# A change to a kernel

A Trainium2 kernel in raw Bass. Each change is traced through the code before it is run; then its result is given, and at the end why.

## The inputs

From the reference program:

~~~python
kernel_name = 'mk_xattn_ffn_d1_seqx_r8_773ff0'
~~~

The reference program's inputs, by name, type and shape:

~~~text
x: float32 [8, 128, 128]
ctx_1024: float32 [8, 128, 128]
L0_xattn_Wq: float32 [128, 128]
L0_xattn_bq: float32 [128]
L0_xattn_Wk: float32 [128, 128]
L0_xattn_bk: float32 [128]
L0_xattn_Wv: float32 [128, 128]
L0_xattn_bv: float32 [128]
L0_xattn_Wo: float32 [128, 128]
L0_xattn_bo: float32 [128]
L0_ffn_ln_gamma: float32 [128]
L0_ffn_ln_beta: float32 [128]
L0_ffn_gate_w: float32 [8, 128]
L0_ffn_w1: float32 [8, 256, 128]
L0_ffn_w2: float32 [8, 128, 256]
~~~

## The kernel

This version passes the check below. Parts that the changes do not touch are left out, as marked.

~~~python
from contextlib import ExitStack
import concourse.bass as bass
from concourse import mybir
F32 = mybir.dt.float32
F32R = mybir.dt.float32r
BF16 = mybir.dt.bfloat16
I32 = mybir.dt.int32
ALU = mybir.AluOpType
ACT = mybir.ActivationFunctionType
AX_X = mybir.AxisListType.X
P = 128
B, S, D = 8, 128, 128
H, DK = 16, 8
G = H // 2
E, F = 8, 256
FH = F // P
EPS = 1e-5
SEGS = 6
K_SEG_PART = (0, 1, 2, 0, 1, 0)
Q_SEG_PART = (0, 0, 0, 1, 1, 2)
VW = DK + 1
WIN = 128
VCOLS = H * VW + WIN - VW
HALF = 4
CH = 2
UNITS = E * CH
def build(nc, x, ctxT, pack_k, pack_v, row, w1T, w2T, ones, out):
    with ExitStack() as ctx:
        def sb(name, shape, dt=F32):
            return ctx.enter_context(nc.sbuf_tensor(name, shape, dt))
        def sem(name):
            return ctx.enter_context(nc.semaphore(name))
# ... lines 33 to 36 left out
        bk_sb, bq_sb, gam_sb, bet_sb = (pk[:, 3 * D + i:3 * D + i + 1] for i in range(4))
# ... lines 38 to 44 left out
        ones_mat = sb("ones_mat", [P, P])
# ... lines 46 to 52 left out
        k_part = sb("k_part", [P, 3, B * S], BF16)
        q_part = sb("q_part", [P, 3, B * S], BF16)
        rest = sb("rest", [P, 4, HALF * S])
        k_res = sb("k_res", [P, G, B, S], BF16)
        q_res = sb("q_res", [P, G, B, S], BF16)
        v_res = sb("v_res", [P, B, VCOLS])
        k_st = [sb(f"k_st{u}", [P, G, S], BF16) for u in range(2)]
        q_st = [sb(f"q_st{u}", [P, G, S], BF16) for u in range(2)]
# ... lines 61 to 72 left out
        xf_T = sb("xf_T", [P, B * S])
        stats3 = sb("stats3", [P, B, 6])
        mv3 = sb("mv3", [P, B, 2])
        rs3 = sb("rs3", [P, 2, B])
        xf_hi = sb("xf_hi", [P, B * S], F32R)
        xf_lo = sb("xf_lo", [P, B * S], F32R)
        gb = sb("gb", [P, 2, E])
        lg = sb("lg", [P, 4, B, E])
        lmax, lsum, lrec = sb("lmax", [P, B]), sb("lsum", [P, B]), sb("lrec", [P, B])
        pr = sb("pr", [P, B, E])
        rk = sb("rk", [P, 2, B, E, E])
# ... lines 84 to 91 left out
        ps = ctx.enter_context(nc.psum_tensor("ps", [P, 8, 512], F32))
        ps_s = ps[:, 0:2, :].rearrange("p j (g n) -> p j g n", n=S)
        ps_t = ps[:, 2:4, :].rearrange("p j (g n) -> p j g n", n=S)
        ps_o = [ps[:, 4 + h, :] for h in range(2)]
        ps_a, ps_b = ps[:, 6, :], ps[:, 7, :]
        ps_nm = ps_a[0:4 * G, 0:S // 2].bitcast(BF16)
        ps_xT = ps_a[:, 128:256]
        ps_oT, ps_op = ps_b[:, 0:128], ps_b[:, 128:256]
        ps_lg = ps_b[:, 256:256 + B * E]
        ps_gs = ps_b[:, 384:384 + 2 * E]
        in_x = [sem(f"in_x{h}") for h in range(2)]
        in_ctx = [sem(f"in_ctx{h}") for h in range(2)]
        in_pk, in_pv, in_rw = sem("in_pk"), sem("in_pv"), sem("in_rw")
        in_kones = sem("in_kones")
        filled_c, filled_k, filled_q, filled_v, filled_1 = sem("filled_c"), sem("filled_k"), sem("filled_q"), sem("filled_v"), sem("filled_1")
# ... lines 107 to 115 left out
        stack_k = [sem(f"stack_k{h}") for h in range(2)]
        stack_q = [sem(f"stack_q{h}") for h in range(2)]
        vproj_done, v_done = sem("vproj_done"), sem("v_done")
        v_in = [sem(f"v_in{u}") for u in range(2)]
        kst_done, qst_done = sem("kst_done"), sem("qst_done")
        row_in = [sem(f"row_in{u}") for u in range(2)]
        s_done, max_done, nmh_done, nm_done, nmT_done, nmT_sb = (
            sem(n) for n in ("s_done", "max_done", "nmh_done", "nm_done", "nmT_done", "nmT_sb"))
        t_done, p_done, av_done, rden_done, on_done = (
            sem(n) for n in ("t_done", "p_done", "av_done", "rden_done", "on_done"))
        oT_done, oT_sb, op_done, x1_done, st2_done, mv2_done, rstd2_done, xf_done, st3_done = (
            sem(n) for n in ("oT_done", "oT_sb", "op_done", "x1_done", "st2_done", "mv2_done", "rstd2_done",
                             "xf_done", "st3_done"))
        xT_done, xT_sb, xhi_done, xlo_done, xb_done = sem("xT_done"), sem("xT_sb"), sem("xhi_done"), sem("xlo_done"), sem("xb_done")
        gb_done = sem("gb_done")
        mv3_done, rstd3_done, lg_mm, gate_step, lexp_done, comb_done = (
            sem(n) for n in ("mv3_done", "rstd3_done", "lg_mm", "gate_step", "lexp_done", "comb_done"))
# ... lines 133 to 139 left out
        def after(eng, s, n):
            if not isinstance(n, int) or n > 0:
                eng.wait_ge(s, n)
        def both(t, c):
            return 2 * t + c
        def attention_steps(step):
            def run(eng):
                for c in range(2):
                    step(0, c, c)
                with eng.Fori(1, B // 2 - 1) as t:
                    for c in range(2):
                        step(t, c, 2 + c)
                for c in range(2):
                    step(B // 2 - 1, c, B - 2 + c)
            return run
        @block.sync
        def _(sp):
# ... lines 157 to 167 left out
            def segments(part, res, seg_part, h, hi, rst, lo, fill, done):
                for want, (s_ready) in ((0, hi), (1, rst), (2, lo)):
                    for s in range(SEGS):
                        if seg_part[s] == want:
                            sp.wait_ge(s_ready, 1)
                            sp.wait_ge(fill, 1 + h)
                            dst = res[s:P:DK, :, HALF * h:HALF * (h + 1), :].rearrange("p g b n -> p g (b n)")
                            src = part[:, want, HALF * S * h:HALF * S * (h + 1)]
                            sp.dma_start(dst, src).then_inc(done, 16)
            segments(k_part, k_res, K_SEG_PART, 0, hi_done[0], mid_done[0], lo_done[0], filled_k, stack_k[0])
            segments(q_part, q_res, Q_SEG_PART, 0, hi_done[1], mid_done[1], lo_done[1], filled_q, stack_q[0])
            def load_v(t, c):
                u = c % 2
                after(sp, av_done, 2 * both(t, c) - 2)
                sp.dma_start(v_st[u][:, :], v_res[:, both(t, c), :]).then_inc(v_in[u], 16)
            def rows(t, c):
                u = c % 2
                sp.wait_ge(nmT_sb, both(t, c) + 1)
                for j in range(2):
                    sp.dma_start(q_st[u][64 * j + 6:64 * j + 8, :, :],
                                 nm_T[u][2 * G * j:2 * G * (j + 1), :]).then_inc(row_in[u], 16)
            def weights_load(t, u):
                e = 2 * t + u
                after(sp, w1l_done, e - 1)
                sp.dma_start(w1_raw[u][:, :], w1T[e, :, :]).then_inc(w1_in[u], 16)
                after(sp, f2_done, CH * (e - 1))
                sp.dma_start(w2_sb[u][:, :, :], w2T[e, :, :, :]).then_inc(w2_in[u], 16)
            sp.wait_ge(v_done, 1)
            load_v(0, 0)
            load_v(0, 1)
            segments(k_part, k_res, K_SEG_PART, 1, hi_done[2], mid_done[2], lo_done[2], filled_k, stack_k[1])
            rows(0, 0)
            segments(q_part, q_res, Q_SEG_PART, 1, hi_done[3], mid_done[3], lo_done[3], filled_q, stack_q[1])
            sp.wait_ge(v_done, 2)
            for u in range(2):
                weights_load(0, u)
            def step(t, c, b):
                if b + 1 < B:
                    rows(t, c + 1)
                if b + 2 < B:
                    load_v(t, c + 2)
            attention_steps(step)(sp)
            with sp.Fori(1, E // 2) as t:
                for u in range(2):
# ... lines 212 to 218 left out
        def _(pool):
            steps = [0]
            def chained(ins, t=None):
                steps[0] += 1
                ins.then_inc(pool_step, 1)
                pool.wait_ge(pool_step, steps[0])
# ... lines 225 to 228 left out
            def inv_root(w, var, count):
                n = w.shape[2]
                count(nc.gpsimd.tensor_tensor(w[:, 0, :], var, consts[:, 0, 0:n], ALU.add))
                return nc.gpsimd.tensor_tensor(w[:, 1, :], w[:, 0, :], consts[:, 1, 0:n], ALU.pow)
            def half1(w, h):
                return w[:, :, HALF * h:HALF * (h + 1)]
            def root1(h):
                pool.wait_ge(mv1_done, HALF * (h + 1))
                inv_root(half1(rs1, h), mv1[:, HALF * h:HALF * (h + 1), 1], chained).then_inc(rstd1_done, 1)
# ... lines 238 to 254 left out
            def root2(t, c):
                u = c % 2
                b = both(t, c)
                pool.wait_ge(mv2_done, b + 1)
                k = [0]
                def count(ins):
                    k[0] += 1
                    ins.then_inc(pool_step, 1)
                    pool.wait_ge(pool_step, b * CHAIN2 + (base + k[0]))
                after(pool, xf_done, b - 1)
                count(inv_root(rs2[u], mv2[u][:, 1:2], count))
                count(nc.gpsimd.tensor_tensor(rs2[u][:, 2, :], mv2[u][:, 0:1], consts[:, 2, 0:1], ALU.mult))
                nc.gpsimd.tensor_tensor(rs2[u][:, 3, :], rs2[u][:, 2, :], rs2[u][:, 1, :], ALU.mult)\
                    .then_inc(rstd2_done, 1)
                assert k[0] == CHAIN2, k[0]
            def x_lo(t, c):
                b = both(t, c)
                pool.wait_ge(xT_sb, b + 1)
                nc.gpsimd.tensor_tensor(xf_lo[:, bass.ds(b * S, S)], xf_T[:, bass.ds(b * S, S)], xf_hi[:, bass.ds(b * S, S)],
                                        ALU.subtract).then_inc(xlo_done, 1)
# ... lines 275 to 277 left out
                for c in range(2):
                    x_lo(t, c - 2)
                    root2(t, c)
            for c in range(2):
                x_lo(B // 2 - 1, c)
            steps[0] = base + B * CHAIN2
            pool.wait_ge(mv3_done, B)
            inv_root(rs3, mv3[:, :, 1], chained).then_inc(rstd3_done, 1)
        @block.scalar
        def _(act):
            def hi_part(n, bank, bias, part, h):
                act.wait_ge(proj_done[n], 1)
                nc.scalar.activation(part[:, 0, HALF * S * h:HALF * S * (h + 1)], ps[:, bank, :], ACT.Identity,
                                     bias=bias).then_inc(hi_done[n], 1)
            def mid_part(n, part, h):
                act.wait_ge(rest_done[n], 1)
                nc.scalar.activation(part[:, 1, HALF * S * h:HALF * S * (h + 1)], rest[:, n, :],
                                     ACT.Identity).then_inc(mid_done[n], 1)
            def xnT_copy(h):
                act.wait_ge(xnT_done, h + 1)
                nc.scalar.activation(xn_T[:, HALF * S * h:HALF * S * (h + 1)], ps[:, 1 + 4 * h, :],
                                     ACT.Identity).then_inc(xnT_sb, 1)
            act.wait_ge(filled_c, 1)
            nc.scalar.activation(warm[:, :], consts[:, 0, 0:1], ACT.Exp).then_inc(warm_done, 1)
            act.wait_ge(in_pk, 16)
            hi_part(0, 0, bk_sb, k_part, 0)
            mid_part(0, k_part, 0)
            xnT_copy(0)
            hi_part(1, 2, bq_sb, q_part, 0)
            hi_part(2, 4, bk_sb, k_part, 1)
            mid_part(1, q_part, 0)
            mid_part(2, k_part, 1)
            xnT_copy(1)
            def exps(t, c, h):
                b = both(t, c)
                act.wait_ge(t_done, 2 * b + h + 1)
                after(act, av_done, 2 * b + h - 1)
                nc.scalar.activation(prob[h][:, :, :, :], ps_t, ACT.Exp, scale=float(DK) ** -0.5)\
                    .then_inc(p_done, 1)
            def second_norm(t, c):
                b = both(t, c)
                act.wait_ge(rstd2_done, b + 1)
                nc.scalar.activation(xf[c % 2][:, :], x_all[:, b, :], ACT.Identity, scale=rs2[c % 2][:, 1, :],
                                     bias=rs2[c % 2][:, 3, :]).then_inc(xf_done, 1)
            def rows_out(t, c):
                b = both(t, c)
                act.wait_ge(nmT_done, b + 1)
                after(act, row_in[c % 2], 32 * (t + c // 2))
                nc.scalar.activation(nm_T[c % 2][:, :], ps_nm, ACT.Identity).then_inc(nmT_sb, 1)
            def oT_copy(t, c):
                b = both(t, c)
                act.wait_ge(oT_done, b + 1)
                nc.scalar.activation(o_T[c % 2][:, :], ps_oT, ACT.Identity).then_inc(oT_sb, 1)
            def x_T(t, c):
                b = both(t, c)
                act.wait_ge(xT_done, b + 1)
                nc.scalar.activation(xf_hi[:, bass.ds(b * S, S)], ps_xT, ACT.Identity).then_inc(xhi_done, 1)
                nc.scalar.activation(xf_T[:, bass.ds(b * S, S)], ps_xT, ACT.Identity).then_inc(xT_sb, 1)
            def k_copy(t, c, b):
                if b % HALF == 0:
                    act.wait_ge(stack_k[b // HALF], 16 * SEGS)
                if b == 0:
                    act.wait_ge(in_kones, 32)
                after(act, t_done, 2 * both(t, c) - 2)
                nc.scalar.activation(k_st[c % 2][:, :, :], k_res[:, :, both(t, c), :], ACT.Identity)\
                    .then_inc(kst_done, 1)
            k_copy(0, 0, 0)
            k_copy(0, 1, 1)
            rows_out(0, 0)
            hi_part(3, 5, bq_sb, q_part, 1)
            mid_part(3, q_part, 1)
            act.wait_ge(stack_k[1], 16 * SEGS)
            def step(t, c, b):
                exps(t, c, 0)
                if b >= 2:
                    second_norm(t, c - 2)
                if b + 1 < B:
                    rows_out(t, c + 1)
                if b >= 1:
                    oT_copy(t, c - 1)
                exps(t, c, 1)
                if b + 2 < B:
                    k_copy(t, c + 2, 1)
                if b >= 2:
                    x_T(t, c - 2)
            attention_steps(step)(act)
            last = B // 2 - 1
            second_norm(last, 0)
            oT_copy(last, 1)
            x_T(last, 0)
            second_norm(last, 1)
            x_T(last, 1)
            act.wait_ge(gate_step, 7)
            nc.scalar.activation(pr[:, :, :], lg[:, 0, :, :], ACT.Exp).then_inc(lexp_done, 1)
            def gelu(t, n):
                k = 4 * t + n
                act.wait_ge(f1_done, k + 1)
                after(act, f2_done, k - 1)
                nc.scalar.activation(h_sb[n % 2][:, :, :], ps[:, 2 * (n % 2):2 * (n % 2) + 2, :], ACT.Gelu)\
                    .then_inc(gelu_done, 1)
            for n in range(4):
                gelu(0, n)
            with act.Fori(1, E // 2) as t:
                for n in range(4):
                    gelu(t, n)
        @block.vector
        def _(dve):
            nc.vector.memset(k_res[:, :, 0:HALF, :].bitcast(I32), 0).then_inc(filled_k, 1)
            def stats(h):
                dve.wait_ge(in_x[h], 16)
                for b in range(HALF * h, HALF * (h + 1)):
                    nc.vector.bn_stats(stats1[:, b, :], x_all[:, b, :]).then_inc(st1_done, 1)
                for b in range(HALF * h, HALF * (h + 1)):
                    dve.wait_ge(st1_done, b + 1)
                    nc.vector.bn_aggr(mv1[:, b, :], stats1[:, b, :]).then_inc(mv1_done, 1)
            def normal(h):
                dve.wait_ge(rstd1_done, h + 1)
                for b in range(HALF * h, HALF * (h + 1)):
                    nc.vector.tensor_scalar(xn[:, b, :], x_all[:, b, :], mv1[:, b, 0:1], rs1[:, 1, b:b + 1],
                                            ALU.subtract, ALU.mult).then_inc(xn_done, 1)
            def parts(n, bank, bias, part, h):
                dve.wait_ge(hi_done[n], 1)
                a = slice(HALF * S * h, HALF * S * (h + 1))
                nc.vector.scalar_tensor_tensor(out=rest[:, n, :], in0=ps[:, bank, :], scalar=bias,
                                               in1=part[:, 0, a], op0=ALU.add, op1=ALU.subtract)\
                    .then_inc(rest_done[n], 1)
                dve.wait_ge(mid_done[n], 1)
                nc.vector.tensor_tensor(part[:, 2, a], rest[:, n, :], part[:, 1, a], ALU.subtract)\
                    .then_inc(lo_done[n], 1)
            def values(h):
                dve.wait_ge(vproj_done, h + 1)
                dve.wait_ge(filled_v, h + 1)
                dve.wait_ge(in_rw, 16)
                nc.vector.tensor_tensor(
                    v_res[:, HALF * h:HALF * (h + 1), 0:H * VW].rearrange("p b (h e) -> p b h e", e=VW)[:, :, :, 0:DK],
                    ps[:, 3 + 4 * h, :].rearrange("p (b h d) -> p b h d", b=HALF, d=DK),
                    bv_sb.rearrange("p (o h d) -> p o h d", o=1, d=DK).broadcast_to([P, HALF, H, DK]),
                    ALU.add).then_inc(v_done, 1)
            def q_copy(t, c):
                after(dve, t_done, 2 * both(t, c) - 2)
                nc.vector.tensor_copy(q_st[c % 2][:, :, :], q_res[:, :, both(t, c), :]).then_inc(qst_done, 1)
            stats(0)
            normal(0)
            parts(0, 0, bk_sb, k_part, 0)
            stats(1)
            parts(1, 2, bq_sb, q_part, 0)
            values(0)
            normal(1)
            parts(2, 4, bk_sb, k_part, 1)
            dve.wait_ge(in_pk, 16)
            nc.vector.tensor_copy(id_bf[:, :], id_sb).then_inc(id_ready, 1)
            dve.wait_ge(stack_q[0], 16 * SEGS)
            q_copy(0, 0)
            q_copy(0, 1)
            nc.vector.tensor_scalar(gb[:, 0, :], gate_sb, gam_sb, None, ALU.mult).then_inc(gb_done, 1)
            nc.vector.tensor_scalar(gb[:, 1, :], gate_sb, bet_sb, None, ALU.mult).then_inc(gb_done, 1)
            def maxima(t, c, h):
                b = both(t, c)
                dve.wait_ge(s_done, 2 * b + h + 1)
                after(dve, nm_done, b - 1)
                nc.vector.tensor_reduce(mx[c % 2][:, :, 4 * h:4 * h + 4], ps_s, AX_X, ALU.max)\
                    .then_inc(max_done, 1)
            def minus(t, c):
                b = both(t, c)
                u = c % 2
                dve.wait_ge(max_done, 2 * b + 2)
                after(dve, nmT_done, b - 1)
                nc.vector.tensor_scalar(nm[u][:, :, 0, :], mx[u][:, :, :], -1.0, None, ALU.mult).then_inc(nmh_done, 1)
                dve.wait_ge(nmh_done, b + 1)
                nc.vector.scalar_tensor_tensor(out=nm[u][:, :, 1, :], in0=mx[u][:, :, :], scalar=-1.0,
                                               in1=nm[u][:, :, 0, :], op0=ALU.mult, op1=ALU.subtract)\
                    .then_inc(nm_done, 1)
            def norm(t, c):
                b = both(t, c)
                dve.wait_ge(av_done, 2 * b + 2)
                acc = ps[:, 4:6, 0:8 * VW].rearrange("p a (h e) -> p a h e", e=VW)
                after(dve, on_done, b)
                nc.vector.reciprocal(rden[:, :, :], acc[:, :, :, DK]).then_inc(rden_done, 1)
                dve.wait_ge(rden_done, b + 1)
                nc.vector.tensor_tensor(
                    o_n[c % 2][:, :].rearrange("p (a h d) -> p a h d", a=2, d=DK), acc[:, :, :, 0:DK],
                    rden[:, :, :].rearrange("p a (h o) -> p a h o", o=1).broadcast_to([P, 2, H // 2, DK]), ALU.mult)\
                    .then_inc(on_done, 1)
            def residual(t, c):
                b = both(t, c)
                u = c % 2
                dve.wait_ge(op_done, b + 1)
                if c < 2 and isinstance(t, int):
                    dve.wait_ge(xb_done, 1)
                nc.vector.tensor_tensor(x_all[:, b, :], ps_op, x_all[:, b, :], ALU.add).then_inc(x1_done, 1)
                dve.wait_ge(xb_done, 1)
                dve.wait_ge(x1_done, b + 1)
                nc.vector.bn_stats(stats2[u][:, :], x_all[:, b, :]).then_inc(st2_done, 1)
                dve.wait_ge(xb_done, 1)
                dve.wait_ge(st2_done, b + 1)
                nc.vector.bn_aggr(mv2[u][:, :], stats2[u][:, :]).then_inc(mv2_done, 1)
            def stats_xf(t, c):
                b = both(t, c)
                dve.wait_ge(xb_done, 1)
                dve.wait_ge(xf_done, b + 1)
                nc.vector.bn_stats(stats3[:, b, :], xf[c % 2][:, :]).then_inc(st3_done, 1)
            maxima(0, 0, 0)
            maxima(0, 0, 1)
            minus(0, 0)
            parts(3, 5, bq_sb, q_part, 1)
            maxima(0, 1, 0)
            values(1)
            dve.wait_ge(stack_q[1], 16 * SEGS)
            def step(t, c, b):
                if b + 1 < B:
                    maxima(t, c + 1, 1)
                    minus(t, c + 1)
                if b >= 1:
                    norm(t, c - 1)
                if b + 2 < B:
                    q_copy(t, c + 2)
                if b >= 2:
                    stats_xf(t, c - 2)
                if b >= 1:
                    residual(t, c - 1)
                if b + 2 < B:
                    maxima(t, c + 2, 0)
            attention_steps(step)(dve)
            last = B // 2 - 1
            norm(last, 1)
            stats_xf(last, 0)
            residual(last, 1)
            stats_xf(last, 1)
            def weights_split(t, u):
                e = 2 * t + u
                dve.wait_ge(w1_in[u], 16 * (t + 1))
                after(dve, f1_done, CH * (e - 1))
                nc.vector.tensor_copy(w1_hi[u][:, :], w1_raw[u][:, :]).then_inc(w1h_done, 1)
                dve.wait_ge(w1h_done, e + 1)
                nc.vector.tensor_tensor(w1_lo[u][:, :], w1_raw[u][:, :], w1_hi[u][:, :], ALU.subtract)\
                    .then_inc(w1l_done, 1)
            for u in range(2):
                weights_split(0, u)
            for b in range(B):
                dve.wait_ge(st3_done, b + 1)
                nc.vector.bn_aggr(mv3[:, b, :], stats3[:, b, :]).then_inc(mv3_done, 1)
            steps = [0]
            def chained(ins):
                steps[0] += 1
                ins.then_inc(gate_step, 1)
                dve.wait_ge(gate_step, steps[0])
            def over_e(a):
                return a.rearrange("p (b o) -> p b o", o=1).broadcast_to([P, B, E])
            def over_b(a):
                return a.rearrange("p (o e) -> p o e", o=1).broadcast_to([P, B, E])
            dve.wait_ge(mv3_done, B)
            dve.wait_ge(lg_mm, 1)
            chained(nc.vector.tensor_tensor(lg[:, 1, :, :], mv3[:, :, 0:1].broadcast_to([P, B, E]), over_b(ps_gs[:, 0:E]), ALU.mult))
            chained(nc.vector.tensor_tensor(lg[:, 2, :, :], ps_lg.rearrange("p (b e) -> p b e", e=E),
                                            lg[:, 1, :, :], ALU.subtract))
            dve.wait_ge(rstd3_done, 1)
            chained(nc.vector.tensor_tensor(lg[:, 1, :, :], lg[:, 2, :, :], over_e(rs3[:, 1, :]), ALU.mult))
            chained(nc.vector.tensor_tensor(lg[:, 2, :, :], lg[:, 1, :, :], over_b(ps_gs[:, E:2 * E]), ALU.add))
            chained(nc.vector.tensor_reduce(lmax[:, :], lg[:, 2, :, :], AX_X, ALU.max))
            chained(nc.vector.tensor_tensor(lg[:, 3, :, :], lg[:, 2, :, :], over_e(lmax[:, :]), ALU.subtract))
            chained(nc.vector.tensor_copy(lg[:, 0, :, :], lg[:, 3, :, :]))
            dve.wait_ge(lexp_done, 1)
            chained(nc.vector.tensor_reduce(lsum[:, :], pr[:, :, :], AX_X, ALU.add))
            chained(nc.vector.reciprocal(lrec[:, :], lsum[:, :]))
            chained(nc.vector.tensor_tensor(lg[:, 1, :, :], pr[:, :, :], over_e(lrec[:, :]), ALU.mult))
            prob_e = lg[:, 1, :, :]
            for b in range(B):
                mine = prob_e[:, b, :].rearrange("p (e o) -> p e o", o=1).broadcast_to([P, E, E])
                their = prob_e[:, b, :].rearrange("p (o e) -> p o e", o=1).broadcast_to([P, E, E])
                nc.vector.tensor_tensor(rk[:, 0, b, :, :], their, mine, ALU.is_gt).then_inc(gate_step, 1)
                nc.vector.tensor_tensor(rk[:, 1, b, :, :], their, mine, ALU.is_equal).then_inc(gate_step, 1)
            steps[0] += 2 * B
            dve.wait_ge(gate_step, steps[0])
            low_b = low_sb.rearrange("p (o n) -> p o n", o=1).broadcast_to([P, B, E * E])
            eq = rk[:, 1, :, :, :].rearrange("p b a c -> p b (a c)")
# ... lines 553 to 561 left out
            def weigh(t, u):
                e = 2 * t + u
                after(dve, acc_done, CH * (e - 1))
                nc.vector.tensor_copy(cw[u][:, :], comb[:, :, e]).then_inc(cw_done, 1)
                dve.wait_ge(cw_done, e + 1)
            def accumulate(t, n):
                k = 4 * t + n
                u, ch = n // 2, n % 2
                dve.wait_ge(f2_done, k + 1)
                after(dve, acc_done, k - 1)
                for i in range(4):
                    tile = 4 * ch + i
                    last = nc.vector.scalar_tensor_tensor(
                        out=x_all[:, tile, :], in0=ps[:, 4 + n % 2, 128 * i:128 * i + 128],
                        scalar=cw[u][:, tile:tile + 1], in1=x_all[:, tile, :], op0=ALU.mult, op1=ALU.add)
                last.then_inc(acc_done, 1)
            def experts(t, more):
                for n in range(4):
                    if n % 2 == 0:
                        weigh(t, n // 2)
                    accumulate(t, n)
                    if n % 2 == 0 and more:
                        weights_split(t + 1, n // 2)
# ... lines 585 to 589 left out
        def _(pe):
            def proj(n, bank, w, src, h):
                nc.tensor.matmul(ps[:, bank, :], w, src[:, HALF * S * h:HALF * S * (h + 1)],
                                 start=True, stop=True).then_inc(proj_done[n], 1)
            def turn(h):
                for b in range(HALF * h, HALF * (h + 1)):
                    pe.wait_ge(xn_done, b + 1)
                    i = b % HALF
                    last = nc.tensor.transpose(ps[:, 1 + 4 * h, 128 * i:128 * i + 128], xn[:, b, :], id_sb)
                last.then_inc(xnT_done, 1)
            def vproj(h):
                for b in range(HALF * h, HALF * (h + 1)):
                    i = b % HALF
                    last = nc.tensor.matmul(ps[:, 3 + 4 * h, 128 * i:128 * i + 128], ctx_T[:, S * b:S * b + S],
                                            wv_sb, start=True, stop=True)
                last.then_inc(vproj_done, 1)
            pe.wait_ge(in_pk, 16)
            pe.wait_ge(in_ctx[0], 16)
            proj(0, 0, wk_sb, ctx_T, 0)
            pe.wait_ge(in_pv, 16)
            vproj(0)
            turn(0)
            pe.wait_ge(xnT_sb, 1)
            proj(1, 2, wq_sb, xn_T, 0)
            pe.wait_ge(in_ctx[1], 16)
# ... lines 615 to 619 left out
            def rows64(j):
                return slice(64 * j, 64 * j + 64)
            def scores(t, c, h):
                b = both(t, c)
                u = c % 2
                if h == 0:
                    pe.wait_ge(kst_done, b + 1)
                    pe.wait_ge(qst_done, b + 1)
                after(pe, max_done, 2 * b + h)
                for i in range(4):
                    for j in range(2):
                        last = nc.tensor.matmul(ps_s[:, j, i, :], q_st[u][rows64(j), 4 * h + i, :],
                                                k_st[u][rows64(j), 4 * h + i, :], start=True, stop=True)
                last.then_inc(s_done, 1)
            def scores_T(t, c, h):
                b = both(t, c)
                u = c % 2
                if h == 0:
                    pe.wait_ge(row_in[u], 32 * (t + c // 2 + 1))
                after(pe, p_done, 2 * b + h)
                for i in range(4):
                    for j in range(2):
                        last = nc.tensor.matmul(ps_t[:, j, i, :], k_st[u][rows64(j), 4 * h + i, :],
                                                q_st[u][rows64(j), 4 * h + i, :], start=True, stop=True)
                last.then_inc(t_done, 1)
            def minus_T(t, c, b):
                pe.wait_ge(nm_done, both(t, c) + 1)
                nc.tensor.transpose(ps_nm, nm[c % 2][:, :, :, :].rearrange("p j a g -> p (j a g)"), id_bf[:, :])\
                    .then_inc(nmT_done, 1)
            def products(t, c, h, between=None):
                b = both(t, c)
                pe.wait_ge(p_done, 2 * b + h + 1)
                if h == 0:
                    pe.wait_ge(v_in[c % 2], 16 * (t + c // 2 + 1))
                if h == 0:
                    after(pe, on_done, b)
                for i in range(8):
                    if h == 0 and i == 4 and between:
                        between()
                    head = 8 * h + i
                    last = nc.tensor.matmul(ps_o[h][:, VW * i:VW * i + WIN], prob[h][:, head % 2, head // 2 % 4, :],
                                            v_st[c % 2][:, VW * head:VW * head + WIN], start=True, stop=True)
                last.then_inc(av_done, 1)
            def out_T(t, c):
                b = both(t, c)
                pe.wait_ge(on_done, b + 1)
                after(pe, x1_done, b)
                nc.tensor.transpose(ps_oT, o_n[c % 2][:, :], id_sb).then_inc(oT_done, 1)
            def out_proj(t, c):
                pe.wait_ge(oT_sb, both(t, c) + 1)
                nc.tensor.matmul(ps_op, o_T[c % 2][:, :], wo_sb, start=True, stop=True).then_inc(op_done, 1)
            def turn_x(t, c, b):
                pe.wait_ge(xf_done, both(t, c) + 1)
                if b + 3 < B:
                    pe.wait_ge(nmT_sb, both(t, c) + 4)
                nc.tensor.transpose(ps_xT, xf[c % 2][:, :], id_sb).then_inc(xT_done, 1)
            scores(0, 0, 0)
            scores(0, 0, 1)
            pe.wait_ge(id_ready, 1)
            minus_T(0, 0, 0)
            scores(0, 1, 0)
            def step(t, c, b):
                scores_T(t, c, 0)
                if b + 1 < B:
                    scores(t, c + 1, 1)
                if b >= 1:
                    products(t, c - 1, 1)
                scores_T(t, c, 1)
                if b + 1 < B:
                    minus_T(t, c + 1, b + 1)
                if b >= 1:
                    out_T(t, c - 1)
                products(t, c, 0, (lambda: out_proj(t, c - 1)) if b >= 1 else None)
                if b >= 2:
                    turn_x(t, c - 2, b - 2)
                if b + 2 < B:
                    scores(t, c + 2, 0)
            attention_steps(step)(pe)
            products(B // 2 - 1, 1, 1)
            out_T(B // 2 - 1, 1)
            turn_x(B // 2 - 1, 0, B - 2)
            out_proj(B // 2 - 1, 1)
            def logits(b):
                pe.wait_ge(xT_sb, b + 1)
                return nc.tensor.matmul(ps_lg[:, E * b:E * b + E], xf_T[:, S * b:S * b + S], gb[:, 0, :],
                                        start=True, stop=True)
            pe.wait_ge(x1_done, B)
            pe.wait_ge(filled_1, 1)
            pe.wait_ge(gb_done, 2)
            nc.tensor.matmul(ps_gs, ones_mat[:, :], gb[:, :, :], start=True, stop=True)
            for b in range(B - 1):
                logits(b)
            turn_x(B // 2 - 1, 1, B - 1)
            logits(B - 1).then_inc(lg_mm, 1)
            pe.wait_ge(xlo_done, B)
            def first(t, n):
                k = 4 * t + n
                u, ch = (n // 2) % 2, n % 2
                e = 2 * t + n // 2
                pe.wait_ge(w1l_done, e + 1)
                after(pe, gelu_done, k - 1)
                a = slice(512 * ch, 512 * ch + 512)
                for fh in range(FH):
                    w = slice(P * fh, P * fh + P)
                    for i, (l, r) in enumerate(((w1_lo, xf_hi), (w1_hi, xf_lo), (w1_hi, xf_hi))):
                        last = nc.tensor.matmul(ps[:, 2 * (n % 2) + fh, :], l[u][:, w], r[:, a],
                                                start=(i == 0), stop=(i == 2))
                last.then_inc(f1_done, 1)
            def second(t, n):
                k = 4 * t + n
                u = n // 2
                pe.wait_ge(gelu_done, k + 1)
                if n % 2 == 0:
                    pe.wait_ge(w2_in[u], 16 * (t + 1))
                after(pe, acc_done, k - 1)
                for i in range(4):
                    for fh in range(FH):
                        last = nc.tensor.matmul(ps[:, 4 + n % 2, 128 * i:128 * i + 128],
                                                h_sb[n % 2][:, fh, 128 * i:128 * i + 128], w2_sb[u][:, fh, :],
                                                start=(fh == 0), stop=(fh == FH - 1))
                last.then_inc(f2_done, 1)
            first(0, 0)
            for n in range(4):
                first(0, n + 1)
                second(0, n)
            with pe.Fori(1, E // 2 - 1) as t:
# ... lines 746 to 752 left out
def kernel(**inputs):
# ... lines 754 to 775 left out
    args = {k: nc.dram_tensor(f"in_{k}", v.shape, mybir.dt.from_np(v.dtype), kind="ExternalInput").ap()
            for k, v in arrays.items()}
    out = nc.dram_tensor("out", (B, S, D), F32, kind="ExternalOutput").ap()
# ... lines 779 to 782 left out
~~~

## The check

Each version is built for the chip and then run in the instruction-level simulator with its race detector on. The run must end, and the outputs must be finite and agree with the reference within bounds. A version can fail by a data race, a semaphore race, a deadlock, NaN or inf, wrong values, a read of memory that it has not written, or a refusal by the build. The simulator fills memory that was never written with NaN and refuses most reads of bytes that still belong to an earlier tile. The race detector takes semaphore waits and drains, with what follows from them, as order. Queue order serves between TensorE's matmuls and transposes, except in the row-tile case below; on another engine it does not order a compute instruction's write after an earlier compute instruction's read, whatever the distance. It also counts as data races, when nothing orders them, two engines on one PSUM bank and 32-partition quadrant, reads included; two matmuls from different row tiles of one tiling mode into one bank and quadrant; and two Pool instructions in which different Q7 cores both read or both write the same 16 partitions, the cores being counted from each operand's start partition. A wait on an engine's compute instruction covers its earlier compute instructions. Most reads of SBUF or PSUM bytes last written under another tensor's name are refused, padding included.

## Change 1, to the kernel above

~~~diff
--- before.py
+++ after.py
@@ -95,10 +95,10 @@
         ps_o = [ps[:, 4 + h, :] for h in range(2)]
         ps_a, ps_b = ps[:, 6, :], ps[:, 7, :]
         ps_nm = ps_a[0:4 * G, 0:S // 2].bitcast(BF16)
-        ps_xT = ps_a[:, 128:256]
+        ps_xT = ps_b[:, 384:512]
         ps_oT, ps_op = ps_b[:, 0:128], ps_b[:, 128:256]
-        ps_lg = ps_b[:, 256:256 + B * E]
-        ps_gs = ps_b[:, 384:384 + 2 * E]
+        ps_lg = ps_a[:, 256:256 + B * E]
+        ps_gs = ps_a[:, 384:384 + 2 * E]
         in_x = [sem(f"in_x{h}") for h in range(2)]
         in_ctx = [sem(f"in_ctx{h}") for h in range(2)]
         in_pk, in_pv, in_rw = sem("in_pk"), sem("in_pv"), sem("in_rw")
@@ -197,15 +197,15 @@
             load_v(0, 1)
             segments(k_part, k_res, K_SEG_PART, 1, hi_done[2], mid_done[2], lo_done[2], filled_k, stack_k[1])
             rows(0, 0)
+            rows(0, 1)
             segments(q_part, q_res, Q_SEG_PART, 1, hi_done[3], mid_done[3], lo_done[3], filled_q, stack_q[1])
             sp.wait_ge(v_done, 2)
             for u in range(2):
                 weights_load(0, u)
             def step(t, c, b):
-                if b + 1 < B:
+                if 1 <= b < B - 1:
                     rows(t, c + 1)
-                if b + 2 < B:
-                    load_v(t, c + 2)
+                    load_v(t, c + 1)
             attention_steps(step)(sp)
             with sp.Fori(1, E // 2) as t:
                 for u in range(2):
@@ -278,11 +278,13 @@
                 for c in range(2):
                     x_lo(t, c - 2)
                     root2(t, c)
-            for c in range(2):
-                x_lo(B // 2 - 1, c)
+            x_lo(B // 2 - 1, 0)
             steps[0] = base + B * CHAIN2
+            pool.wait_ge(mv3_done, B - 1)
+            inv_root(rs3[:, :, 0:B - 1], mv3[:, 0:B - 1, 1], chained).then_inc(rstd3_done, 1)
             pool.wait_ge(mv3_done, B)
-            inv_root(rs3, mv3[:, :, 1], chained).then_inc(rstd3_done, 1)
+            inv_root(rs3[:, :, B - 1:B], mv3[:, B - 1:B, 1], chained).then_inc(rstd3_done, 1)
+            x_lo(B // 2 - 1, 1)
         @block.scalar
         def _(act):
             def hi_part(n, bank, bias, part, h):
@@ -301,13 +303,10 @@
             nc.scalar.activation(warm[:, :], consts[:, 0, 0:1], ACT.Exp).then_inc(warm_done, 1)
             act.wait_ge(in_pk, 16)
             hi_part(0, 0, bk_sb, k_part, 0)
+            xnT_copy(0)
             mid_part(0, k_part, 0)
-            xnT_copy(0)
             hi_part(1, 2, bq_sb, q_part, 0)
-            hi_part(2, 4, bk_sb, k_part, 1)
             mid_part(1, q_part, 0)
-            mid_part(2, k_part, 1)
-            xnT_copy(1)
             def exps(t, c, h):
                 b = both(t, c)
                 act.wait_ge(t_done, 2 * b + h + 1)
@@ -333,29 +332,37 @@
                 act.wait_ge(xT_done, b + 1)
                 nc.scalar.activation(xf_hi[:, bass.ds(b * S, S)], ps_xT, ACT.Identity).then_inc(xhi_done, 1)
                 nc.scalar.activation(xf_T[:, bass.ds(b * S, S)], ps_xT, ACT.Identity).then_inc(xT_sb, 1)
-            def k_copy(t, c, b):
-                if b % HALF == 0:
-                    act.wait_ge(stack_k[b // HALF], 16 * SEGS)
-                if b == 0:
-                    act.wait_ge(in_kones, 32)
-                after(act, t_done, 2 * both(t, c) - 2)
-                nc.scalar.activation(k_st[c % 2][:, :, :], k_res[:, :, both(t, c), :], ACT.Identity)\
+            def k_copy(t, c, h):
+                after(act, t_done, 2 * (both(t, c) - 2) + h + 1)
+                a = slice(4 * h, 4 * h + 4)
+                nc.scalar.activation(k_st[c % 2][:, a, :], k_res[:, a, both(t, c), :], ACT.Identity)\
                     .then_inc(kst_done, 1)
+            hi_part(2, 4, bk_sb, k_part, 1)
+            act.wait_ge(stack_k[0], 16 * SEGS)
+            act.wait_ge(in_kones, 32)
             k_copy(0, 0, 0)
+            k_copy(0, 0, 1)
+            mid_part(2, k_part, 1)
+            xnT_copy(1)
+            k_copy(0, 1, 0)
             k_copy(0, 1, 1)
+            hi_part(3, 5, bq_sb, q_part, 1)
             rows_out(0, 0)
-            hi_part(3, 5, bq_sb, q_part, 1)
-            mid_part(3, q_part, 1)
-            act.wait_ge(stack_k[1], 16 * SEGS)
             def step(t, c, b):
                 exps(t, c, 0)
+                if b + 1 < B:
+                    rows_out(t, c + 1)
+                if b == 0:
+                    mid_part(3, q_part, 1)
+                if b + 2 < B:
+                    if b == 1:
+                        act.wait_ge(stack_k[1], 16 * SEGS)
+                    k_copy(t, c + 2, 0)
                 if b >= 2:
                     second_norm(t, c - 2)
-                if b + 1 < B:
-                    rows_out(t, c + 1)
+                exps(t, c, 1)
                 if b >= 1:
                     oT_copy(t, c - 1)
-                exps(t, c, 1)
                 if b + 2 < B:
                     k_copy(t, c + 2, 1)
                 if b >= 2:
@@ -363,20 +370,22 @@
             attention_steps(step)(act)
             last = B // 2 - 1
             second_norm(last, 0)
+            x_T(last, 0)
             oT_copy(last, 1)
-            x_T(last, 0)
             second_norm(last, 1)
             x_T(last, 1)
-            act.wait_ge(gate_step, 7)
-            nc.scalar.activation(pr[:, :, :], lg[:, 0, :, :], ACT.Exp).then_inc(lexp_done, 1)
             def gelu(t, n):
                 k = 4 * t + n
                 act.wait_ge(f1_done, k + 1)
                 after(act, f2_done, k - 1)
                 nc.scalar.activation(h_sb[n % 2][:, :, :], ps[:, 2 * (n % 2):2 * (n % 2) + 2, :], ACT.Gelu)\
                     .then_inc(gelu_done, 1)
-            for n in range(4):
-                gelu(0, n)
+            gelu(0, 0)
+            gelu(0, 1)
+            act.wait_ge(gate_step, 7)
+            nc.scalar.activation(pr[:, :, :], lg[:, 0, :, :], ACT.Exp).then_inc(lexp_done, 1)
+            gelu(0, 2)
+            gelu(0, 3)
             with act.Fori(1, E // 2) as t:
                 for n in range(4):
                     gelu(t, n)
@@ -413,24 +422,26 @@
                     ps[:, 3 + 4 * h, :].rearrange("p (b h d) -> p b h d", b=HALF, d=DK),
                     bv_sb.rearrange("p (o h d) -> p o h d", o=1, d=DK).broadcast_to([P, HALF, H, DK]),
                     ALU.add).then_inc(v_done, 1)
-            def q_copy(t, c):
-                after(dve, t_done, 2 * both(t, c) - 2)
-                nc.vector.tensor_copy(q_st[c % 2][:, :, :], q_res[:, :, both(t, c), :]).then_inc(qst_done, 1)
+            def q_copy(t, c, h):
+                after(dve, t_done, 2 * (both(t, c) - 2) + h + 1)
+                a = slice(4 * h, 4 * h + 4)
+                nc.vector.tensor_copy(q_st[c % 2][:, a, :], q_res[:, a, both(t, c), :]).then_inc(qst_done, 1)
             stats(0)
             normal(0)
             parts(0, 0, bk_sb, k_part, 0)
             stats(1)
-            parts(1, 2, bq_sb, q_part, 0)
-            values(0)
-            normal(1)
-            parts(2, 4, bk_sb, k_part, 1)
             dve.wait_ge(in_pk, 16)
             nc.vector.tensor_copy(id_bf[:, :], id_sb).then_inc(id_ready, 1)
-            dve.wait_ge(stack_q[0], 16 * SEGS)
-            q_copy(0, 0)
-            q_copy(0, 1)
+            parts(1, 2, bq_sb, q_part, 0)
+            normal(1)
+            values(0)
+            parts(2, 4, bk_sb, k_part, 1)
             nc.vector.tensor_scalar(gb[:, 0, :], gate_sb, gam_sb, None, ALU.mult).then_inc(gb_done, 1)
             nc.vector.tensor_scalar(gb[:, 1, :], gate_sb, bet_sb, None, ALU.mult).then_inc(gb_done, 1)
+            dve.wait_ge(stack_q[0], 16 * SEGS)
+            for c in range(2):
+                for h in range(2):
+                    q_copy(0, c, h)
             def maxima(t, c, h):
                 b = both(t, c)
                 dve.wait_ge(s_done, 2 * b + h + 1)
@@ -465,6 +476,9 @@
                 if c < 2 and isinstance(t, int):
                     dve.wait_ge(xb_done, 1)
                 nc.vector.tensor_tensor(x_all[:, b, :], ps_op, x_all[:, b, :], ALU.add).then_inc(x1_done, 1)
+            def stats_x1(t, c):
+                b = both(t, c)
+                u = c % 2
                 dve.wait_ge(xb_done, 1)
                 dve.wait_ge(x1_done, b + 1)
                 nc.vector.bn_stats(stats2[u][:, :], x_all[:, b, :]).then_inc(st2_done, 1)
@@ -476,33 +490,6 @@
                 dve.wait_ge(xb_done, 1)
                 dve.wait_ge(xf_done, b + 1)
                 nc.vector.bn_stats(stats3[:, b, :], xf[c % 2][:, :]).then_inc(st3_done, 1)
-            maxima(0, 0, 0)
-            maxima(0, 0, 1)
-            minus(0, 0)
-            parts(3, 5, bq_sb, q_part, 1)
-            maxima(0, 1, 0)
-            values(1)
-            dve.wait_ge(stack_q[1], 16 * SEGS)
-            def step(t, c, b):
-                if b + 1 < B:
-                    maxima(t, c + 1, 1)
-                    minus(t, c + 1)
-                if b >= 1:
-                    norm(t, c - 1)
-                if b + 2 < B:
-                    q_copy(t, c + 2)
-                if b >= 2:
-                    stats_xf(t, c - 2)
-                if b >= 1:
-                    residual(t, c - 1)
-                if b + 2 < B:
-                    maxima(t, c + 2, 0)
-            attention_steps(step)(dve)
-            last = B // 2 - 1
-            norm(last, 1)
-            stats_xf(last, 0)
-            residual(last, 1)
-            stats_xf(last, 1)
             def weights_split(t, u):
                 e = 2 * t + u
                 dve.wait_ge(w1_in[u], 16 * (t + 1))
@@ -511,11 +498,47 @@
                 dve.wait_ge(w1h_done, e + 1)
                 nc.vector.tensor_tensor(w1_lo[u][:, :], w1_raw[u][:, :], w1_hi[u][:, :], ALU.subtract)\
                     .then_inc(w1l_done, 1)
+            maxima(0, 0, 0)
+            maxima(0, 0, 1)
+            minus(0, 0)
+            maxima(0, 1, 0)
+            maxima(0, 1, 1)
+            minus(0, 1)
+            parts(3, 5, bq_sb, q_part, 1)
+            values(1)
+            def step(t, c, b):
+                if b + 2 < B:
+                    if b == 1:
+                        dve.wait_ge(stack_q[1], 16 * SEGS)
+                    q_copy(t, c + 2, 0)
+                if b >= 1:
+                    norm(t, c - 1)
+                if b + 2 < B:
+                    q_copy(t, c + 2, 1)
+                    maxima(t, c + 2, 0)
+                if b >= 1:
+                    residual(t, c - 1)
+                if b + 2 < B:
+                    maxima(t, c + 2, 1)
+                    minus(t, c + 2)
+                if b >= 1:
+                    stats_x1(t, c - 1)
+                if b >= 2:
+                    stats_xf(t, c - 2)
+            attention_steps(step)(dve)
+            last = B // 2 - 1
             for u in range(2):
                 weights_split(0, u)
-            for b in range(B):
+            norm(last, 1)
+            stats_xf(last, 0)
+            for b in range(B - 1):
                 dve.wait_ge(st3_done, b + 1)
                 nc.vector.bn_aggr(mv3[:, b, :], stats3[:, b, :]).then_inc(mv3_done, 1)
+            residual(last, 1)
+            stats_x1(last, 1)
+            stats_xf(last, 1)
+            dve.wait_ge(st3_done, B)
+            nc.vector.bn_aggr(mv3[:, B - 1, :], stats3[:, B - 1, :]).then_inc(mv3_done, 1)
             steps = [0]
             def chained(ins):
                 steps[0] += 1
@@ -530,7 +553,7 @@
             chained(nc.vector.tensor_tensor(lg[:, 1, :, :], mv3[:, :, 0:1].broadcast_to([P, B, E]), over_b(ps_gs[:, 0:E]), ALU.mult))
             chained(nc.vector.tensor_tensor(lg[:, 2, :, :], ps_lg.rearrange("p (b e) -> p b e", e=E),
                                             lg[:, 1, :, :], ALU.subtract))
-            dve.wait_ge(rstd3_done, 1)
+            dve.wait_ge(rstd3_done, 2)
             chained(nc.vector.tensor_tensor(lg[:, 1, :, :], lg[:, 2, :, :], over_e(rs3[:, 1, :]), ALU.mult))
             chained(nc.vector.tensor_tensor(lg[:, 2, :, :], lg[:, 1, :, :], over_b(ps_gs[:, E:2 * E]), ALU.add))
             chained(nc.vector.tensor_reduce(lmax[:, :], lg[:, 2, :, :], AX_X, ALU.max))
@@ -541,12 +564,11 @@
             chained(nc.vector.reciprocal(lrec[:, :], lsum[:, :]))
             chained(nc.vector.tensor_tensor(lg[:, 1, :, :], pr[:, :, :], over_e(lrec[:, :]), ALU.mult))
             prob_e = lg[:, 1, :, :]
-            for b in range(B):
-                mine = prob_e[:, b, :].rearrange("p (e o) -> p e o", o=1).broadcast_to([P, E, E])
-                their = prob_e[:, b, :].rearrange("p (o e) -> p o e", o=1).broadcast_to([P, E, E])
-                nc.vector.tensor_tensor(rk[:, 0, b, :, :], their, mine, ALU.is_gt).then_inc(gate_step, 1)
-                nc.vector.tensor_tensor(rk[:, 1, b, :, :], their, mine, ALU.is_equal).then_inc(gate_step, 1)
-            steps[0] += 2 * B
+            mine = prob_e.rearrange("p b (e o) -> p b e o", o=1).broadcast_to([P, B, E, E])
+            their = prob_e.rearrange("p b (o e) -> p b o e", o=1).broadcast_to([P, B, E, E])
+            nc.vector.tensor_tensor(rk[:, 0, :, :, :], their, mine, ALU.is_gt).then_inc(gate_step, 1)
+            nc.vector.tensor_tensor(rk[:, 1, :, :, :], their, mine, ALU.is_equal).then_inc(gate_step, 1)
+            steps[0] += 2
             dve.wait_ge(gate_step, steps[0])
             low_b = low_sb.rearrange("p (o n) -> p o n", o=1).broadcast_to([P, B, E * E])
             eq = rk[:, 1, :, :, :].rearrange("p b a c -> p b (a c)")
@@ -606,9 +628,9 @@
             pe.wait_ge(in_pk, 16)
             pe.wait_ge(in_ctx[0], 16)
             proj(0, 0, wk_sb, ctx_T, 0)
+            turn(0)
             pe.wait_ge(in_pv, 16)
             vproj(0)
-            turn(0)
             pe.wait_ge(xnT_sb, 1)
             proj(1, 2, wq_sb, xn_T, 0)
             pe.wait_ge(in_ctx[1], 16)
@@ -622,9 +644,8 @@
             def scores(t, c, h):
                 b = both(t, c)
                 u = c % 2
-                if h == 0:
-                    pe.wait_ge(kst_done, b + 1)
-                    pe.wait_ge(qst_done, b + 1)
+                pe.wait_ge(kst_done, 2 * b + h + 1)
+                pe.wait_ge(qst_done, 2 * b + h + 1)
                 after(pe, max_done, 2 * b + h)
                 for i in range(4):
                     for j in range(2):
@@ -642,11 +663,11 @@
                         last = nc.tensor.matmul(ps_t[:, j, i, :], k_st[u][rows64(j), 4 * h + i, :],
                                                 q_st[u][rows64(j), 4 * h + i, :], start=True, stop=True)
                 last.then_inc(t_done, 1)
-            def minus_T(t, c, b):
+            def minus_T(t, c):
                 pe.wait_ge(nm_done, both(t, c) + 1)
                 nc.tensor.transpose(ps_nm, nm[c % 2][:, :, :, :].rearrange("p j a g -> p (j a g)"), id_bf[:, :])\
                     .then_inc(nmT_done, 1)
-            def products(t, c, h, between=None):
+            def products(t, c, h, at=None, between=None):
                 b = both(t, c)
                 pe.wait_ge(p_done, 2 * b + h + 1)
                 if h == 0:
@@ -654,7 +675,7 @@
                 if h == 0:
                     after(pe, on_done, b)
                 for i in range(8):
-                    if h == 0 and i == 4 and between:
+                    if i == at:
                         between()
                     head = 8 * h + i
                     last = nc.tensor.matmul(ps_o[h][:, VW * i:VW * i + WIN], prob[h][:, head % 2, head // 2 % 4, :],
@@ -668,50 +689,35 @@
             def out_proj(t, c):
                 pe.wait_ge(oT_sb, both(t, c) + 1)
                 nc.tensor.matmul(ps_op, o_T[c % 2][:, :], wo_sb, start=True, stop=True).then_inc(op_done, 1)
-            def turn_x(t, c, b):
-                pe.wait_ge(xf_done, both(t, c) + 1)
-                if b + 3 < B:
-                    pe.wait_ge(nmT_sb, both(t, c) + 4)
+            def turn_x(t, c, ahead):
+                pe.wait_ge(x1_done, both(t, c) + ahead)
                 nc.tensor.transpose(ps_xT, xf[c % 2][:, :], id_sb).then_inc(xT_done, 1)
             scores(0, 0, 0)
             scores(0, 0, 1)
             pe.wait_ge(id_ready, 1)
-            minus_T(0, 0, 0)
             scores(0, 1, 0)
+            minus_T(0, 0)
+            scores(0, 1, 1)
             def step(t, c, b):
                 scores_T(t, c, 0)
-                if b + 1 < B:
-                    scores(t, c + 1, 1)
-                if b >= 1:
-                    products(t, c - 1, 1)
+                if b == 0:
+                    minus_T(t, c + 1)
+                else:
+                    products(t, c - 1, 1, 2 if b + 1 < B else None, lambda: minus_T(t, c + 1))
                 scores_T(t, c, 1)
-                if b + 1 < B:
-                    minus_T(t, c + 1, b + 1)
+                if b + 2 < B:
+                    scores(t, c + 2, 0)
                 if b >= 1:
                     out_T(t, c - 1)
-                products(t, c, 0, (lambda: out_proj(t, c - 1)) if b >= 1 else None)
+                def between():
+                    if b >= 1:
+                        out_proj(t, c - 1)
+                    if b + 2 < B:
+                        scores(t, c + 2, 1)
+                products(t, c, 0, 4, between)
                 if b >= 2:
-                    turn_x(t, c - 2, b - 2)
-                if b + 2 < B:
-                    scores(t, c + 2, 0)
+                    turn_x(t, c - 2, 2)
             attention_steps(step)(pe)
-            products(B // 2 - 1, 1, 1)
-            out_T(B // 2 - 1, 1)
-            turn_x(B // 2 - 1, 0, B - 2)
-            out_proj(B // 2 - 1, 1)
-            def logits(b):
-                pe.wait_ge(xT_sb, b + 1)
-                return nc.tensor.matmul(ps_lg[:, E * b:E * b + E], xf_T[:, S * b:S * b + S], gb[:, 0, :],
-                                        start=True, stop=True)
-            pe.wait_ge(x1_done, B)
-            pe.wait_ge(filled_1, 1)
-            pe.wait_ge(gb_done, 2)
-            nc.tensor.matmul(ps_gs, ones_mat[:, :], gb[:, :, :], start=True, stop=True)
-            for b in range(B - 1):
-                logits(b)
-            turn_x(B // 2 - 1, 1, B - 1)
-            logits(B - 1).then_inc(lg_mm, 1)
-            pe.wait_ge(xlo_done, B)
             def first(t, n):
                 k = 4 * t + n
                 u, ch = (n // 2) % 2, n % 2
@@ -738,7 +744,27 @@
                                                 h_sb[n % 2][:, fh, 128 * i:128 * i + 128], w2_sb[u][:, fh, :],
                                                 start=(fh == 0), stop=(fh == FH - 1))
                 last.then_inc(f2_done, 1)
+            last = B // 2 - 1
+            def logits(b):
+                pe.wait_ge(xT_sb, b + 1)
+                return nc.tensor.matmul(ps_lg[:, E * b:E * b + E], xf_T[:, S * b:S * b + S], gb[:, 0, :],
+                                        start=True, stop=True)
+            products(last, 1, 1)
+            turn_x(last, 0, 1)
+            pe.wait_ge(max_done, 2 * B)
+            pe.wait_ge(xlo_done, B // CH)
             first(0, 0)
+            pe.wait_ge(xT_sb, B - 1)
+            out_T(last, 1)
+            pe.wait_ge(filled_1, 1)
+            pe.wait_ge(gb_done, 2)
+            nc.tensor.matmul(ps_gs, ones_mat[:, :], gb[:, :, :], start=True, stop=True)
+            out_proj(last, 1)
+            for b in range(B - 1):
+                logits(b)
+            turn_x(last, 1, 1)
+            logits(B - 1).then_inc(lg_mm, 1)
+            pe.wait_ge(xlo_done, B)
             for n in range(4):
                 first(0, n + 1)
                 second(0, n)
~~~

### Trace

1. The hunks, in order.
   - `ps_xT` moves to bank 7 columns 384:512; `ps_lg` and `ps_gs` move to bank 6.
   - sync: `rows(0, 1)` comes early; the step does `rows(t, c + 1)` and `load_v(t, c + 1)` for 1 <= b < 7.
   - Pool: the `rs3` root is split at B - 1, and `x_lo` of tile 7 goes last.
   - ACT: the prologue is reordered, `k_copy` is split in halves, `mid_part(3)` moves into step 0, the tail is reordered, and two `gelu` come before the gate exponent.
   - DVE: `q_copy` is split in halves, `residual` and `stats_x1` are separated, the steps are reordered, the tail changes, `rstd3_done` is awaited at 2, and the `rk` compares become 4-D.
   - PE: `scores` waits per half, `minus_T` moves into `products`, `turn_x` gets a new wait, and the tail is reordered around `first(0, 0)`.

2. Half copies. Do the counts fit? `kst_done` and `qst_done` rise by two per tile, and `scores` waits for `2 * b + h + 1`. Tile 0 wants 1 and 2; tile 4 wants 9 and 10; tile 7 wants 15 and 16. The overwrite of tile b's half h waits for `t_done` at `2 * (b' - 2) + h + 1`; for b' = 2 that is 1 and 2, exactly `scores_T(0, h)`, which reads only groups 4h to 4h+3. For b' = 0 and 1 the value is at most 0 and `after` drops it. The counts fit.

3. Second-half sources. Step 1 copies tile 3 and step 2 copies tile 4, the first tile of the upper half. The waits `stack_k[1]` and `stack_q[1]` sit at b == 1, so they precede it. Can they hang? The q segments follow `rows(0, 1)`, which needs `nmT_sb` 2. That comes from `rows_out(0, 1)` in ACT step 0, after `minus_T(0, 1)` in PE step 0, after `minus(0, 1)` before the DVE steps. `mid_part(3)` follows it, and `parts(3)` lies before the DVE steps. No cycle.

4. Rows and values on sync. Steps 1 to 6 send rows 2 to 7 and load values 2 to 7, once each; `load_v` for tile 2 waits for `av_done` 2, which is `products(0, 1)` in PE step 1. Tile 7 waits for 12, `products(5, 1)` in PE step 6. Closed by those counts.

5. Bank 6 in the loop. `minus_T(b + 1)` overwrites what `rows_out(b)` reads. Earlier in that PE step `scores_T(b, 0)` waits on `row_in`, whose DMA was issued after `nmT_sb` reached b + 1. The ACT read is finished.

6. Early bank uses. `products(0, 0)` and `products(0, 1)` write banks 4 and 5, which `parts(2)` and `parts(3)` read. PE step 0 runs `scores(2, 0)` first, waiting for `qst_done` 5; that increment follows `parts(3)` and `values(1)` on DVE. A wait covers earlier work of that engine.

7. Bank 7 in the loop, middle trip b = 4. PE runs `out_T(3)`, `out_proj(3)`, `turn_x(2)`. Before `out_T(3)`, `x_T(1)` must have been read: `scores_T(4, 1)` waits for `p_done` 9, set by `exps(4, 0)`, after ACT step 3 and its `x_T(1)`. `x1_done` 3 covers `residual(2)`. `out_proj(3)` waits for `oT_sb` 4. `turn_x(2)` waits for `x1_done` 2 + 2 = 4, so the DVE read by `residual(3)` is over. The Trainium skill's PSUM page says hardware does not arbitrate two engines on one bank and quadrant; these waits keep them apart here.

8. `turn_x` no longer waits on `xf_done`. Does something else order its read of `xf` in the loop? At b = 4 it reads `xf[0]`, written by `second_norm(2)`. In ACT step 4, `second_norm(t, c - 2)` precedes `oT_copy(t, c - 1)`, and PE's `out_proj(3)`, inside `products(4, 0)`, waited for that copy's `oT_sb` 4. So the write is covered for every in-loop `turn_x`, from tile 0 at b = 2 to tile 5 at b = 7.

9. The same question in the tail. PE runs `products(last, 1, 1)` and then `turn_x(last, 0, 1)`. The only wait of the latter is `x1_done` >= 6 + 1 = 7, already met for the in-loop `turn_x(5)` (5 + 2 = 7). `products(7, 1)` waits for `p_done` 16, the increment of `exps(7, 1)` in ACT step 7. The writer of tile 6 is `second_norm(last, 0)`, after all ACT steps. It needs `rstd2_done` 7, hence `mv2_done` 7 from `stats_x1(6)`, which DVE issues after the `residual(6)` that set `x1_done` to 7.
   Thus the satisfied wait comes before the write, not after it. PE's latest ACT knowledge is `exps(7, 1)` or `oT_copy(6)`, both in step 7, before `second_norm(6)`. Nothing orders the read of `xf[0]` after the write.

10. The same transpose writes `ps_xT` in bank 7. ACT's `x_T(5)` reads it at the end of step 7, after `oT_copy(6)` and `exps(7, 1)`. PE has no wait on `xT_sb` 6 before `turn_x(6)`; `xT_sb` B - 1 comes only after `first(0, 0)`. So a PE write and ACT reads of the same bank and quadrants are also unordered.

11. Tile 7: `turn_x(last, 1, 1)` waits for `x1_done` 8, from `residual(7)`. `second_norm(7)` needs `stats_x1(7)` after it. `logits(6)` waits for `xT_sb` 7 and `out_proj(7)` for `oT_sb` 8; both ACT instructions precede `second_norm(last, 1)`. The read of `xf[1]` is unordered as well.

12. Other places. `stats_x1(b)` rewrites `stats2[u]` after the `bn_aggr` of b - 2: `stats_xf(b - 2)` on DVE already waited for `xf_done`, which follows `mv2_done`. `first(0, 0)` writes banks 0 and 1 after `max_done` 16 and uses columns 0:512, for which `xlo_done` 4 is awaited. `rstd3_done` 2 matches the two Pool increments. Can the tail hang? ACT's `second_norm(6)` needs nothing of PE's tail, so PE does not block it there.

13. Weighing: the tail transposes of tiles 6 and 7 lack any order after the writes of `xf`, on every schedule, because the awaited `residual` precedes the write in its own dependency chain. The bank 7 overlap with `x_T(5)` has the same root. Stale values could follow, but a detector working from order would report first. The forecast is a data race.

Verdict before the run: it fails with a data race (chance of passing: 4 in 100).

### Result

The version failed with a data race.

~~~text
PsumBankConflict: PSUM bank conflict (core 0): Activation READ(ps) and the earlier PE WRITE(ps) both use PSUM bank 7, partitions 0-31, and nothing orders them: the earlier instruction is PE instruction #433 and engine Activation is only synchronized with PE instructions through #424.
Prior Instruction I-1696 :  PE Matmult wait:S[x1_done]>=7 out=[dt.float32@ps_set+3968:[[4096, 128], [1, 128]]] in=[dt.float32@pk_set+256:[[396, 128], [1, 128]], dt.float32@xf0_set:[[128, 128], [1, 128]]] start_tensor_calc=True stop_tensor_calc=True is_transpose=True tile_size=(128, 128) tile_position=(0, 0)  update:S[xT_done]++1
Current Instruction I-578 : ACT Activation wait:S[xT_done]>=6 out=[dt.float32r@xf_hi_set+640:[[1024, 128], [1, 128]]] in=[dt.float32@ps_set+3968:[[4096, 128], [1, 128]], 0, 1, 0] func=ActivationFunctionType.Identity  update:S[xhi_done]++1
~~~

## Trying a fix

Steps 9 to 11 found it. PE #433 is `turn_x(last, 0, 1)` with `x1_done` >= 7; the Activation read at `xT_done` >= 6 is `x_T(5)`. Each tail transpose needs its own `xf_done` wait, 7 and 8, which also covers earlier `ps_xT` reads.

~~~diff
--- before.py
+++ after.py
@@ -751,4 +751,5 @@
                                         start=True, stop=True)
             products(last, 1, 1)
+            pe.wait_ge(xf_done, B - 1)
             turn_x(last, 0, 1)
             pe.wait_ge(max_done, 2 * B)
@@ -763,4 +764,5 @@
             for b in range(B - 1):
                 logits(b)
+            pe.wait_ge(xf_done, B)
             turn_x(last, 1, 1)
             logits(B - 1).then_inc(lg_mm, 1)
~~~

`second_norm(6)` follows `x_T(5)` on ACT, so `xf_done` 7 orders both the `xf[0]` write and the bank 7 reads before the transpose; 8 does the same for tile 7. Neither norm waits for the transpose behind its new wait: tile 6 needs `stats_x1(6)`, tile 7 needs `out_proj(last, 1)`, already issued. No deadlock follows. The remaining risk is a hidden fault in the reordered tail or in left-out lines; the counts of the printed tail agree. Chance of passing: 90 in 100.

The patched version passed the check.

The pass confirms that the two waits order the tail transposes and that no other fault shows in the simulator; the patched version was not run on a chip. The patch cures the fault: both waits order real reads of `xf` after their writes. All of the change stays, and only the unordered overlap goes. The body of `turn_x` is another place, where in-loop calls would also wait. Neither wait was tested alone.

## Why change 1 failed

The rule comes from the check: two engines on one PSUM bank and quadrant, reads included, need an order. Before the change, `pe.wait_ge(xf_done, both(t, c) + 1)` stood in `turn_x` and so protected the tail calls too.

A chip would be at risk too: the Trainium skill's PSUM page says such an overlap raises an error and gives wrong data, and PE could transpose `xf[0]` before tile 6 is written (not run).

The trace in hindsight. Steps 9 and 10 decided it. Step 10 names the reported pair. Step 9 names the second fault of the same root, the unordered read of `xf[0]`, and step 11 extends it to `xf[1]`. The message shows only the bank conflict. The patched version has neither `xf` fault: its two added waits ask for `xf_done` 7 and 8. Its pass also supports, for the simulator only, the way in which steps 2 to 8 and 12 closed their doubts.

To carry over. When a wait on a producer is replaced by one on an earlier link of its chain, recheck each call, the tail above all: a value already met inside the loop adds no order in the tail, and the old wait may also have covered the other engine's earlier reads of the bank.
